# A change to a kernel

A Trainium2 kernel in raw Bass. Each change is traced through the code before it is run; then its result is given, and at the end why.

## The inputs

From the reference program:

~~~python
kernel_name = 'mk_vit_tower_d2_tok_img512_r4_68f498'
~~~

The reference program's inputs, by name, type and shape:

~~~text
x: float32 [64, 3, 64, 64]
L0_tok_W: float32 [128, 768]
L0_tok_b: float32 [128]
L0_attn_W_in: float32 [512, 128]
L0_attn_b_in: float32 [512]
L0_attn_W_out: float32 [128, 256]
L0_attn_b_out: float32 [128]
L0_ffn_Wg: float32 [128, 8]
L0_ffn_W1: float32 [8, 128, 128]
L0_ffn_b1: float32 [8, 128]
L0_ffn_W2: float32 [8, 128, 128]
L0_ffn_b2: float32 [8, 128]
L0_ffn_gamma: float32 [8, 128]
L0_ffn_beta: float32 [8, 128]
L1_attn_Wq: float32 [8, 128, 128]
L1_attn_bq: float32 [8, 128]
L1_attn_Wk: float32 [8, 128, 128]
L1_attn_bk: float32 [8, 128]
L1_attn_Wv: float32 [8, 128, 128]
L1_attn_bv: float32 [8, 128]
L1_attn_Wo: float32 [1024, 128]
L1_ffn_gate_w: float32 [8, 128]
L1_ffn_biases: float32 [8]
L1_ffn_w1: float32 [8, 128, 256]
L1_ffn_w3: float32 [8, 128, 256]
L1_ffn_w2: float32 [8, 256, 128]
L1_ffn_sw1: float32 [128, 256]
L1_ffn_sw3: float32 [128, 256]
L1_ffn_sw2: float32 [256, 128]
~~~

## The kernel

This version passes the check below. Parts that the changes do not touch are left out, as marked.

~~~python
import math
import concourse.bass as bass
from concourse import mybir
from contextlib import ExitStack
ALU = mybir.AluOpType
ACT = mybir.ActivationFunctionType
AX = mybir.AxisListType
F32 = mybir.dt.float32
F32R = mybir.dt.float32r
BF16 = mybir.dt.bfloat16
U32 = mybir.dt.uint32
I32 = mybir.dt.int32
P = 128
D = 128
TOK = 1024
NT = TOK // P
HALVES = 2
HT = NT // HALVES
# ... lines 19 to 21 left out
HG = 2
E0 = 8
E1 = 9
NH = 8
# ... lines 26 to 29 left out
LOW = 32
B2_ROWS = P
def build(nc, t, out):
    with ExitStack() as ctx:
        def sb(name, shape, dt=F32):
            return ctx.enter_context(nc.sbuf_tensor(name, shape, dt))
        def sem(name):
            return ctx.enter_context(nc.semaphore(name))
        bank = [ctx.enter_context(nc.psum_tensor(f"bank{i}", [P, 512], F32)) for i in range(8)]
# ... lines 39 to 42 left out
        tok_b, gru_bo, m1_bias = rows[:, 0:D], rows[:, D:2 * D], rows[:, 2 * D:2 * D + E0]
        smalls = sb("smalls", [P, 4 + 3 * NH + 3 * E0])
        gru_b = smalls[:, 0:4]
        att_b = smalls[:, 4:4 + 3 * NH].rearrange("p (a n) -> p a n", n=NH)
# ... lines 47 to 50 left out
        wkT, wvT, wo, wqT = (att_w[:, i] for i in range(4))
        m0_w1 = sb("m0_w1", [P, E0, P])
        m0_w2 = sb("m0_w2", [P, E0, D])
        m0_b2 = sb("m0_b2", [B2_ROWS, D])
# ... lines 55 to 58 left out
        ident = sb("ident", [P, P])
        ones = sb("ones", [P, P])
# ... lines 61 to 67 left out
        iota8 = sb("iota8", [P, NT, E0])
# ... lines 69 to 73 left out
        gru_bh = sb("gru_bh", [P, HG])
        GH = sb("GH", [P, NH, D], F32R)
        GL = sb("GL", [P, NH, D], F32R)
        U = sb("U", [P, NH, D])
# ... lines 78 to 84 stand in the diff
        w2c = sb("w2c", [P, E0, D])
        b2_mean = sb("b2_mean", [B2_ROWS, 1])
        b2c = sb("b2c", [B2_ROWS, D])
        b2H = sb("b2H", [B2_ROWS, D], F32R)
        b2p = sb("b2p", [B2_ROWS, D])
# ... lines 90 to 95 left out
        h = sb("h", [P, NT, D])
        hb = sb("hb", [P, NT, D])
        stats = sb("stats", [P, NT, 6])
# ... lines 99 to 104 stand in the diff
        xL = sb("xL", [P, TOK], F32R)
        gru = sb("gru", [P, 4 * HG, HC])
        gf = gru[:, 0:HG]
        gz = gru[:, HG:2 * HG]
        gs = gru[:, 2 * HG:3 * HG]
        gh = [gru[:, 3 * HG:4 * HG], x_place[:, 6 * HC:(6 + HG) * HC].rearrange("p (a c) -> p a c", c=HC)]
        qT = att_w[:, :, :, :].rearrange("p a n d -> p (a n d)").rearrange("p (n c) -> p n c", c=HC)
        zT = [x_place[:, 0:NH * HC].rearrange("p (n c) -> p n c", c=HC), gru[:]]
# ... lines 113 to 132 stand in the diff
        der_all = [x_place[:, (8 + i) * HC:(9 + i) * HC].rearrange("p (a d) -> p a d", d=D) for i in range(2)]
# ... lines 134 to 140 left out
        x_ld = [sem(f"x_ld{i}") for i in range(NT)]
# ... lines 142 to 152 left out
        m0_b2_ld = sem("m0_b2_ld")
        b2_zero = sem("b2_zero")
        gru_hb = sem("gru_hb")
# ... lines 156 to 158 left out
        dve_step = sem("dve_step")
        act_step = sem("act_step")
        tok_mm = sem("tok_mm")
# ... lines 162 to 167 stand in the diff
        xl_rdy = sem("xl_rdy")
        xt_rdy = sem("xt_rdy")
        gru_split = sem("gru_split")
        gru_mm = sem("gru_mm")
        gru_sig = sem("gru_sig")
        gru_cand = sem("gru_cand")
        gru_scan = sem("gru_scan")
        gru_out = sem("gru_out")
        gru_ev = sem("gru_ev")
# ... lines 177 to 184 stand in the diff
        b2_parts = sem("b2_parts")
        b2x_rdy = sem("b2x_rdy")
        w2c_rdy = sem("w2c_rdy")
        gate_mm = sem("gate_mm")
# ... lines 189 to 194 stand in the diff
        h_mm = sem("h_mm")
# ... lines 196 to 204 left out
        bt_rdy = sem("bt_rdy")
# ... lines 206 to 219 left out
        av_mm = sem("av_mm")
        av_hb = sem("av_hb")
        av_ev = sem("av_ev")
# ... lines 223 to 234 left out
        def half(a, hf):
            return a[:, hf * HT:(hf + 1) * HT]
        def cols(hf):
            return slice(hf * HC, (hf + 1) * HC)
        def v3(ap, n):
            return ap.rearrange("p (a b) -> p a b", b=n)
# ... lines 241 to 246 stand in the diff
            if u == U1 - 1 and i >= 2:
                return bank[0]
            return bank[6 + (u % 2 if u >= E1 else 0)]
# ... lines 250 to 281 left out
        def _(g):
            steps = [0]
            def step(ins):
                steps[0] += 1
                ins.then_inc(pool_step, 1)
                g.wait_ge(pool_step, steps[0])
# ... lines 288 to 302 left out
            for at, own, other in ((0, first, second), (LOW, second, first)):
                step(g.memset(own_img[at:at + 1, own], 1.0))
                step(g.memset(other_img[at:at + 1, other], MASKED))
            step(g.iota(iota_i[:], pattern=[[0, NT], [1, E0]], base=0, channel_multiplier=0))
            g.tensor_copy(iota8[:], iota_i[:]).then_inc(consts, 1)
# ... lines 308 to 313 stand in the diff
            step(g.tensor_tensor(gruH[:], gru_w[:], zero[:].broadcast_to([P, 4 * P]), ALU.add))
            g.tensor_tensor(gruL[:], gru_w[:], gruH[:].bitcast(F32), ALU.subtract).then_inc(gru_split, 1)
            def split_w1(e):
                g.wait_ge(w1_ld, 16)
                g.tensor_tensor(w1H[:, e], m0_w1[:, e], zero[:].broadcast_to([P, P]), ALU.add).then_inc(w1_high, 1)
                g.wait_ge(w1_high, e + 1)
                g.tensor_tensor(w1L[:, e], m0_w1[:, e], w1H[:, e].bitcast(F32), ALU.subtract).then_inc(w1_rdy, 1)
            def derived_low(i, high, low):
                g.wait_ge(der_hi, i + 1)
                g.tensor_tensor(low, der_all[i], high.bitcast(F32), ALU.subtract).then_inc(der_lo, 1)
# ... lines 324 to 329 left out
            def gru_bias(hf):
                g.wait_ge(rows_ld, 16)
                g.wait_ge(xn_rdy, hf + 1)
                g.tensor_tensor(half(hb, hf), half(h, hf), gru_bo.unsqueeze(1).broadcast_to([P, HT, D]),
# ... lines 334 to 353 stand in the diff
                g.wait_ge(u_rdy, u + 1)
                if u % E0:
                    g.wait_ge(added, u)
                g.tensor_tensor(half(h, hf), half(h, hf), uu[:, u % 2], ALU.add).then_inc(added, 1)
            def add_betas(hf, after):
# ... lines 359 to 384 stand in the diff
            root(5, 1)
# ... lines 386 to 392 stand in the diff
                g.wait_ge(w13_high, e + 1)
                g.tensor_tensor(low, m1_w13[:, e], high.bitcast(F32), ALU.subtract).then_inc(w13_rdy, 1)
            def att_bias(hf):
                g.wait_ge(small_ev, 2)
                g.tensor_tensor(half(hb, hf), half(h, hf), att_ob[:].unsqueeze(1).broadcast_to([P, HT, D]),
                                ALU.add).then_inc(av_hb, 1)
# ... lines 399 to 413 stand in the diff
            act.dma_start(rows[:], t["rows"].unsqueeze(0).broadcast_to([P, 2 * D + E0])).then_inc(rows_ld, 16)
            act.dma_start(smalls[:], t["smalls"]).then_inc(smalls_ld, 16)
            act.wait_ge(b2_zero, 1)
            for row in (0, LOW):
                act.dma_start(m0_b2[row:row + E0, :], t["m0_b2"]).then_inc(m0_b2_ld, 16)
            act.dma_start(m0_beta[:], t["m0_beta"]).then_inc(beta_ld, 16)
# ... lines 420 to 425 stand in the diff
            def gru_sigmoids(hf, c):
                act.wait_ge(gru_mm, HG * hf + c + 1)
                if hf:
                    act.wait_ge(gru_scan, c + 1)
                act.activation(gf[:, c], bank[2 + c][:], ACT.Sigmoid, bias=gru_bn[:, c:c + 1], scale=-1.0)
                act.activation(gz[:, c], bank[2 + c][:], ACT.Sigmoid, bias=gru_b[:, 2 + c:3 + c])
                act.activation(gs[:, c], bank[c][:], ACT.Sigmoid, bias=gru_b[:, c:c + 1]).then_inc(gru_sig, 1)
            def derived_out(i, high):
                act.wait_ge(der_mm, i + 1)
                ins = act.activation(high, v3(bank[5 + i % 2][:], D), ACT.Copy)
                if i < DERIVED:
                    ins = act.activation(der_all[i], v3(bank[5 + i % 2][:], D), ACT.Copy)
                ins.then_inc(der_hi, 1)
            def w2_mean_of(e):
                return act.activation(w2c[:, e], m0_w2[:, e], ACT.Copy, scale=-1.0 / D, accum_out=w2_mean[:, e:e + 1])
# ... lines 441 to 468 stand in the diff
                act.wait_ge(h_mm, u + 1)
                if u >= 2:
                    act.wait_ge(y_mm, u - 1)
                act.activation(hid0[:, u % 2], bank[4 + u % 2][:], ACT.Relu,
                               bias=m0_b1[:, u % E0:u % E0 + 1]).then_inc(hid_rdy, 1)
# ... lines 474 to 481 left out
            def deviation(u):
# ... lines 483 to 485 left out
                act.activation(sd[:, u % 4], ss[:, u % 4], ACT.Sqrt, scale=1.0 / D,
                               bias=eps_c[:, 0:1]).then_inc(sd_rdy, 1)
            act.wait_ge(act_step, 1)
            relu(0)
            w2_centre(0)
            relu(1)
            w2_centre(1)
            act.wait_ge(small_mm, 3)
            act.activation(att_small[:, NH:3 * NH], bank[3][:, 0:2 * NH], ACT.Copy).then_inc(small_ev, 1)
            act.preload_act_table(ACT.Sqrt)
            square(0)
            w2_centre(2)
            relu(2)
            square(1)
            w2_centre(3)
            for u in range(U0):
# ... lines 502 to 518 stand in the diff
                if i == 0 and hf:
                    act.wait_ge(s_mm, 2)
                act.activation(qT[:, i], bank[Q_BANKS[(NH * hf + i) % 3]][:], ACT.Identity,
                               bias=att_small[:, i:i + 1]).then_inc(q_ev, 1)
            def exps(hf, tp):
                act.wait_ge(s_sub, 2 * hf + tp + 1)
                act.activation(score_q[:, tp], score_q[:, tp], ACT.Exp, scale=SCALE).then_inc(s_exp, 1)
# ... lines 526 to 552 left out
            def silu(q):
                act.wait_ge(a_mm, q + 1)
                if q >= 3:
                    act.wait_ge(hid1_rdy, q - 2)
# ... lines 557 to 562 stand in the diff
                    whole(7, 1)
        @blk.tensor
        def _(pe):
            def three(dst, lh, ll, rh, rl):
# ... lines 567 to 569 left out
            def transposes(n, hf):
                pe.wait_ge(xn_rdy, n + 1)
                if n:
                    pe.wait_ge(xl_rdy, n)
                if n > 2:
                    pe.wait_ge(xt_rdy, n - 2)
                for i in range(HT):
                    ins = pe.transpose(bank[7][:, i * P:(i + 1) * P], xn[:, hf, i], ident[:])
                ins.then_inc(xt_mm, 1)
            def x_ready(n):
# ... lines 580 to 588 stand in the diff
                for c in range(KC):
# ... lines 590 to 592 left out
            def gru_in(hf):
                x_ready(hf)
                for c in range(HG):
                    if hf:
                        pe.wait_ge(gru_sig, c + 1)
                        pe.wait_ge(gru_cand, c + 1)
                    for b in (c, 2 + c):
                        ins = three(bank[b][:], gruH[:, b * P:(b + 1) * P], gruL[:, b * P:(b + 1) * P],
                                    xH[:, cols(hf)], xL[:, cols(hf)])
                    ins.then_inc(gru_mm, 1)
            def gru_project(hf):
# ... lines 604 to 610 stand in the diff
                    if i % 2:
                        ins.then_inc(gru_out, 1)
            def derive(i, left, right):
                if i >= 2:
                    pe.wait_ge(der_hi, i - 1)
                for k in range(4):
                    n = 4 * (i % 2) + k
# ... lines 618 to 650 stand in the diff
                e, hf = u % E0, u // E0
# ... lines 652 to 654 left out
                three(bank[4 + u % 2][:], w1H[:, e], w1L[:, e], xH[:, cols(hf)], xL[:, cols(hf)]).then_inc(h_mm, 1)
            def w2_product(u):
                e = u % E0
                pe.wait_ge(hid_rdy, u + 1)
# ... lines 659 to 664 stand in the diff
                    ins = pe.matmul(y0(u)[:, i * D:(i + 1) * D], hid0[:, u % 2, i * P:(i + 1) * P], w2c[:, e],
                                    start=False, stop=i == HT - 1, skip_group_check=True)
# ... lines 667 to 674 stand in the diff
                pe.wait_ge(gT_ev, hf + 1)
                pe.wait_ge(beta_ld, 16)
                for i in range(HT):
                    ins = pe.matmul(bank[6][:, i * D:(i + 1) * D], gT[:, hf, i * P:(i + 1) * P], m0_beta[:],
                                    start=True, stop=True)
                ins.then_inc(beta_mm, 1)
            transposes(2, 0)
            pe.wait_ge(gru_sig, 2 * HG)
            for n in range(NH):
# ... lines 684 to 697 stand in the diff
                if u + 2 < U0:
                    if u + 2 == E0:
# ... lines 700 to 719 stand in the diff
# ... lines 720 to 722 left out
                    three(bank[Q_BANKS[n % 3]][:], GH[:, i], GL[:, i],
                          xH[:, cols(hf)], xL[:, cols(hf)]).then_inc(q_mm, 1)
            def r_project(hf):
                pe.wait_ge(xt_rdy, HALVES + hf + 1)
                if hf:
                    pe.wait_ge(r_ev, hf)
                else:
                    pe.wait_ge(bt_rdy, 2)
# ... lines 731 to 769 left out
            def project(hf, i):
# ... lines 771 to 777 stand in the diff
                ins.then_inc(av_mm, 1)
            x_ready(4)
            pe.wait_ge(der_lo, DERIVED)
            pe.wait_ge(u_rdy, U0 - 2)
# ... lines 782 to 832 left out
            pe.wait_ge(av_ev, 2 * HALVES)
            w13_products(1)
# ... lines 835 to 841 stand in the diff
                if u + 2 < U1:
                    if u + 2 == E1:
                        x_ready(7)
                        pe.wait_ge(gate_ev, 4)
                    w13_products(u + 2)
        @blk.vector
        def _(v):
            steps = [0]
            def step(ins):
# ... lines 851 to 860 stand in the diff
                    ins = v.bn_stats(stats[:, i], h[:, i])
                step(ins)
                for i in range(hf * HT, (hf + 1) * HT):
                    ins = v.bn_aggr(mv[:, i], stats[:, i])
                step(ins)
                variances(hf)
            def normalise(n, hf):
                v.wait_ge(ln_rstd, n + 1)
                if n >= 2:
                    v.wait_ge(xt_mm, n - 1)
                for i in range(HT):
                    ti = hf * HT + i
                    ins = v.tensor_scalar(xn[:, hf, i], h[:, ti], mv[:, ti, 0:1], rstd[:, ti:ti + 1],
                                          ALU.subtract, ALU.mult)
                ins.then_inc(xn_rdy, 1)
            def low_part(n, hf):
                v.wait_ge(xh_rdy, n + 1)
                v.tensor_tensor(xL[:, cols(hf)], bank[7][:], xH[:, cols(hf)].bitcast(F32),
                                ALU.subtract).then_inc(xl_rdy, 1)
            def residual(hf, banks, made, per_two, biased, taken, meanwhile=None):
# ... lines 881 to 899 left out
            step(v.tensor_scalar(gru_bn[:], gru_b[:, 2:4], -1.0, None, ALU.mult))
            step(v.tensor_scalar(gru_bh[:], gru_b[:, 0:2], 0.5, None, ALU.add))
            v.wait_ge(consts, 1)
            for row0 in (0, LOW):
# ... lines 904 to 932 stand in the diff
                                       ALU.add, ALU.max).then_inc(gru_cand, 1)
            def scan(hf, c):
                v.wait_ge(gru_cand, HG * hf + c + 1)
# ... lines 936 to 988 stand in the diff
                v.tensor_copy(gT[:, hf], bank[6][0:E0, :]).then_inc(gT_ev, 1)
            def betas_out(hf):
                v.wait_ge(beta_mm, hf + 1)
                v.tensor_copy(half(hb, hf), v3(bank[6][:], D)).then_inc(bt_rdy, 1)
            def weigh(u):
                e, hf, k = u % E0, u // E0, u % 2
                v.wait_ge(sd_rdy, u + 1)
                v.reciprocal(inv[:, k], sd[:, u % 4]).then_inc(inv_rdy, 1)
                v.wait_ge(inv_rdy, u + 1)
                v.tensor_tensor(coef[:, k], inv[:, k], comb0[:, e, hf * HT:(hf + 1) * HT], ALU.mult).then_inc(cf_rdy, 1)
# ... lines 999 to 1001 left out
                for i in range(HT):
                    ins = v.scalar_tensor_tensor(uu[:, k, i], y0(u)[:, i * D:(i + 1) * D], coef[:, k, i:i + 1],
# ... lines 1004 to 1021 stand in the diff
                if u == 6:
                    gates(1)
# ... lines 1024 to 1036 stand in the diff
            v.wait_ge(h_done, 3)
            half_stats(1)
            def query_constants(hf):
                v.wait_ge(small_ev, 3)
                v.wait_ge(r_mm, hf + 1)
                v.tensor_tensor(rr[:, hf], v3(bank[6][:, 0:HT * NH], NH),
                                att_small[:, 2 * NH:3 * NH].unsqueeze(1).broadcast_to([P, HT, NH]),
                                ALU.add).then_inc(r_ev, 1)
                v.wait_ge(r_ev, hf + 1)
            def less_maximum(hf, tp, meanwhile=None):
                m = 2 * hf + tp
                v.wait_ge(s_mm, m + 1)
# ... lines 1049 to 1058 stand in the diff
                v.tensor_tensor(score_q[:, tp], score_q[:, tp], row[:, 1].unsqueeze(2).broadcast_to([P, 2 * NH, BLK]),
                                ALU.subtract).then_inc(s_sub, 1)
# ... lines 1061 to 1071 left out
            normalise(5, 1)
# ... lines 1073 to 1085 stand in the diff
            def gated(u, chunks=range(2)):
                for c in chunks:
# ... lines 1088 to 1092 left out
                    v.tensor_tensor(hid1[:, u % 2, c], sa[:, r], bank[3 + r][:], ALU.mult).then_inc(hid1_rdy, 1)
            def accumulate(u):
# ... lines 1095 to 1097 left out
                for i in range(HT):
# ... lines 1099 to 1102 left out
                    ti = hf * HT + i
# ... lines 1104 to 1107 left out
                ins.then_inc(acc_rdy, 1)
# ... lines 1109 to 1121 stand in the diff
                step(ins)
                for i in range(hf * HT, (hf + 1) * HT):
# ... lines 1124 to 1158 stand in the diff
                    biased_best(1)
                if u == 7:
                    sigmoid_gates(1)
# ... lines 1162 to 1199 left out
~~~

## The check

Each version is built for the chip and then run in the instruction-level simulator with its race detector on. The run must end, and the outputs must be finite and agree with the reference within bounds. A version can fail by a data race, a semaphore race, a deadlock, NaN or inf, wrong values, a read of memory that it has not written, or a refusal by the build. The simulator fills memory that was never written with NaN and refuses most reads of bytes that still belong to an earlier tile. The race detector takes semaphore waits and drains, with what follows from them, as order. Queue order serves between TensorE's matmuls and transposes, except in the row-tile case below; on another engine it does not order a compute instruction's write after an earlier compute instruction's read, whatever the distance. It also counts as data races, when nothing orders them, two engines on one PSUM bank and 32-partition quadrant, reads included; two matmuls from different row tiles of one tiling mode into one bank and quadrant; and two Pool instructions in which different Q7 cores both read or both write the same 16 partitions, the cores being counted from each operand's start partition. A wait on an engine's compute instruction covers its earlier compute instructions. Most reads of SBUF or PSUM bytes last written under another tensor's name are refused, padding included.

## Change 1, to the kernel above

~~~diff
--- before.py
+++ after.py
@@ -78,7 +78,6 @@
         bqk = sb("bqk", [P, NH])
         att_small = sb("att_small", [P, 3 * NH])
         att_ob = sb("att_ob", [P, D])
-        ob_row = sb("ob_row", [1, D])
         w1H = sb("w1H", [P, E0, P], F32R)
         w1L = sb("w1L", [P, E0, P], F32R)
         w2_mean = sb("w2_mean", [P, E0])
@@ -99,6 +98,8 @@
         mv = sb("mv", [P, NT, 2])
         ve = sb("ve", [P, NT])
         rstd = sb("rstd", [P, NT])
+        nmean = sb("nmean", [P, NT])
+        shift = sb("shift", [P, NT])
         xn = sb("xn", [P, HALVES, HT, D])
         xT = sb("xT", [P, TOK])
         xH = sb("xH", [P, TOK], F32R)
@@ -113,20 +114,18 @@
         rr = sb("rr", [P, HALVES, HT, NH])
         pT = sb("pT", [P, 2, 2 * NH, BLK])
         score_q = sb("score_q", [P, 2, 2 * NH, BLK])
-        row = sb("row", [P, 4, 2 * NH])
-        lg = sb("lg", [P, NT, E0])
+        row = bank[0][:, 0:8 * NH].rearrange("p (a n) -> p a n", n=2 * NH)
         lgb = sb("lgb", [P, NT, E0])
         top = sb("top", [P, NT, 8])
         topb = sb("topb", [P, NT, 8])
         idx = sb("idx", [P, NT, 8], U32)
-        idf = sb("idf", [P, NT, 2])
         gw2 = sb("gw2", [P, NT, 2])
-        gsum = sb("gsum", [P, 2, NT])
+        ginv = sb("ginv", [P, NT])
         gwt = sb("gwt", [P, NT, 2])
         eq = sb("eq", [P, NT, E0])
+        first_w = sb("first_w", [P, NT, E0])
         comb0 = sb("comb0", [P, E0, NT])
         comb1 = sb("comb1", [P, E1, NT])
-        combt = sb("combt", [P, NT, E0])
         hid0 = x_place[:, 0:2 * HC].rearrange("p (a c) -> p a c", c=HC)
         gT = x_place[0:E0, 2 * HC:4 * HC].rearrange("p (a c) -> p a c", c=HC)
         uu = x_place[:, 4 * HC:6 * HC].rearrange("p (a i d) -> p a i d", a=2, d=D)
@@ -162,6 +161,7 @@
         tok_ev = sem("tok_ev")
         ln_var = sem("ln_var")
         ln_rstd = sem("ln_rstd")
+        ln_shift = sem("ln_shift")
         xn_rdy = sem("xn_rdy")
         xt_mm = sem("xt_mm")
         xh_rdy = sem("xh_rdy")
@@ -177,8 +177,6 @@
         der_mm = sem("der_mm")
         der_hi = sem("der_hi")
         der_lo = sem("der_lo")
-        ob_mm = sem("ob_mm")
-        ob_ev = sem("ob_ev")
         small_mm = sem("small_mm")
         small_ev = sem("small_ev")
         bqk_rdy = sem("bqk_rdy")
@@ -189,6 +187,7 @@
         gate_ev = sem("gate_ev")
         gate_dif = sem("gate_dif")
         gate_exp = sem("gate_exp")
+        comb1_rdy = sem("comb1_rdy")
         comb_rdy = sem("comb_rdy")
         w1_high = sem("w1_high")
         w1_rdy = sem("w1_rdy")
@@ -241,6 +240,7 @@
         DERIVED, AHEAD = 2, 3
         Q_BANKS, Z_BANKS = (4, 5, 1), (4, 5, 6, 7)
         U0, U1 = HALVES * E0, HALVES * E1
+        ON_ACT = (0, 1, 2, 3, 7)
         def y0(u):
             return bank[u % 3]
         def y1(u, i):
@@ -308,6 +308,9 @@
             def root(n, hf):
                 g.wait_ge(ln_var, n + 1)
                 g.tensor_tensor(half(rstd, hf), half(ve, hf), expo[:], ALU.pow).then_inc(ln_rstd, 1)
+                if n in ON_ACT:
+                    g.wait_ge(ln_rstd, n + 1)
+                    g.tensor_tensor(half(shift, hf), half(nmean, hf), half(rstd, hf), ALU.mult).then_inc(ln_shift, 1)
             g.wait_ge(smalls_ld, 16)
             g.tensor_tensor(bqk[:], att_b[:, 0], att_b[:, 1], ALU.mult).then_inc(bqk_rdy, 1)
             g.wait_ge(gru_w_ld, 16)
@@ -334,20 +337,20 @@
                                 ALU.add).then_inc(gru_hb, 1)
             root(0, 0)
             gru_bias(0)
+            split_w1(0)
+            root(1, 1)
+            split_w1(1)
+            split_w1(2)
+            root(2, 0)
+            gru_bias(1)
             g.wait_ge(b2_parts, 1)
             g.tensor_tensor(b2x[:], b2p[:].unsqueeze(1).broadcast_to([B2_ROWS, E0, D]),
                             pick[:].unsqueeze(2).broadcast_to([B2_ROWS, E0, D]), ALU.mult).then_inc(b2x_rdy, 1)
-            split_w1(0)
-            root(1, 1)
-            gru_bias(1)
-            split_w1(1)
-            root(2, 0)
-            g.wait_ge(xn_rdy, 3)
-            split_w1(2)
-            split_w1(3)
-            split_w1(4)
+            for e in range(3, E0):
+                split_w1(e)
+            derived_low(0, GH[:, 0:4], GL[:, 0:4])
             gate_power(0, 0, 1)
-            split_w1(5)
+            derived_low(1, GH[:, 4:8], GL[:, 4:8])
             root(3, 1)
             def add_unit(u):
                 hf = u // E0
@@ -359,26 +362,16 @@
                 g.wait_ge(bt_rdy, hf + 1)
                 g.wait_ge(added, after)
                 g.tensor_tensor(half(h, hf), half(h, hf), half(hb, hf), ALU.add).then_inc(h_done, 1)
-            add_unit(0)
-            split_w1(6)
-            add_unit(1)
-            split_w1(7)
-            for u in range(2, 5):
+            for u in range(6):
                 add_unit(u)
             gate_power(1, 1, 1)
-            add_unit(5)
             add_betas(0, 6)
             g.wait_ge(h_done, 1)
             for u in range(6, 9):
                 add_unit(u)
             root(4, 0)
-            add_unit(9)
-            add_unit(10)
-            derived_low(0, GH[:, 0:4], GL[:, 0:4])
-            add_unit(11)
-            add_unit(12)
-            derived_low(1, GH[:, 4:8], GL[:, 4:8])
-            add_unit(13)
+            for u in range(9, 14):
+                add_unit(u)
             add_betas(1, 14)
             g.wait_ge(h_done, 2)
             add_unit(14)
@@ -386,7 +379,9 @@
             def split_w13(e):
                 high, low = w13[e]
                 g.wait_ge(m1_ld, 16 * 2)
-                if e >= 6:
+                if e in (4, 5):
+                    g.wait_ge(h_mm, U0)
+                if e in (6, 7):
                     g.wait_ge(q_mm, HALVES * NH)
                 g.tensor_tensor(high, m1_w13[:, e], zero[:].unsqueeze(2).broadcast_to([P, 4, P]),
                                 ALU.add).then_inc(w13_high, 1)
@@ -399,15 +394,11 @@
             g.wait_ge(xn_rdy, 6)
             att_bias(0)
             att_bias(1)
-            split_w13(0)
-            split_w13(1)
-            split_w13(2)
-            split_w13(3)
+            for e in range(E1):
+                split_w13(e)
             root(6, 0)
             root(7, 1)
             gate_power(2, 0, 2)
-            for e in range(4, E1):
-                split_w13(e)
             gate_power(3, 1, 2)
         @blk.scalar
         def _(act):
@@ -420,6 +411,15 @@
             def high_part(n, hf):
                 act.wait_ge(xt_mm, n + 1)
                 act.activation(xH[:, cols(hf)], bank[7][:], ACT.Copy).then_inc(xh_rdy, 1)
+            def normalise(n, hf):
+                act.wait_ge(ln_shift, ON_ACT.index(n) + 1)
+                if n >= 2:
+                    act.wait_ge(xt_mm, n - 1)
+                for i in range(HT):
+                    ti = hf * HT + i
+                    ins = act.activation(xn[:, hf, i], h[:, ti], ACT.Identity, bias=shift[:, ti:ti + 1],
+                                         scale=rstd[:, ti:ti + 1])
+                ins.then_inc(xn_rdy, 1)
             def whole(n, hf):
                 act.wait_ge(xl_rdy, n + 1)
                 act.activation(xT[:, cols(hf)], bank[7][:], ACT.Copy).then_inc(xt_rdy, 1)
@@ -441,28 +441,28 @@
             def w2_centre(e):
                 act.activation(w2c[:, e], m0_w2[:, e], ACT.Identity, bias=w2_mean[:, e:e + 1]).then_inc(w2c_rdy, 1)
             act.preload_act_table(ACT.Sigmoid)
+            normalise(0, 0)
             high_part(0, 0)
             act.wait_ge(smalls_ld, 16)
             act.wait_ge(dve_step, 1)
             gru_sigmoids(0, 0)
             gru_sigmoids(0, 1)
+            derived_out(0, GH[:, 0:4])
+            normalise(1, 1)
+            derived_out(1, GH[:, 4:8])
+            act.wait_ge(small_mm, 2)
+            act.activation(att_small[:, 0:NH], bank[7][:, 0:NH], ACT.Copy).then_inc(small_ev, 1)
+            act.activation(att_ob[:], bank[7][:, D:2 * D], ACT.Copy).then_inc(small_ev, 1)
             high_part(1, 1)
-            derived_out(0, GH[:, 0:4])
-            act.wait_ge(ob_mm, 1)
-            act.activation(ob_row[:], bank[4][0:1, 2 * D:3 * D], ACT.Copy).then_inc(ob_ev, 1)
-            act.wait_ge(small_mm, 1)
-            act.activation(att_small[:, 0:NH], bank[6][:, 0:NH], ACT.Copy).then_inc(small_ev, 1)
             act.wait_ge(w2_ld, 16)
             for e in range(E0):
                 ins = w2_mean_of(e)
             ins.then_inc(act_step, 1)
-            gru_sigmoids(1, 0)
-            gru_sigmoids(1, 1)
-            act.wait_ge(small_mm, 2)
-            act.activation(att_ob[:], bank[4][:, D:2 * D], ACT.Copy).then_inc(small_ev, 1)
-            derived_out(1, GH[:, 4:8])
             derived_out(2, U[:, 0:4])
             derived_out(3, U[:, 4:8])
+            gru_sigmoids(1, 0)
+            normalise(2, 0)
+            gru_sigmoids(1, 1)
             high_part(2, 0)
             whole(2, 0)
             def relu(u):
@@ -502,17 +502,19 @@
                 deviation(u)
                 if u + 3 < U0:
                     relu(u + 3)
+                if u == 3:
+                    high_part(3, 1)
+                if u == 4:
+                    whole(3, 1)
+                if u == 12:
+                    high_part(4, 0)
                 if u + 2 < U0:
                     square(u + 2)
                 if u + 4 < E0:
                     w2_centre(u + 4)
                 if u == 1:
-                    high_part(3, 1)
-                if u == 3:
-                    whole(3, 1)
-                if u == 11:
-                    high_part(4, 0)
-                if u == 13:
+                    normalise(3, 1)
+                if u == 14:
                     whole(4, 0)
             def q_out(hf, i):
                 act.wait_ge(q_mm, NH * hf + i + 1)
@@ -557,6 +559,8 @@
                 act.activation(sa[:, q % 3], bank[q % 3][:], ACT.Silu).then_inc(silu_rdy, 1)
             for q in range(2 * U1):
                 silu(q)
+                if q == 1:
+                    normalise(7, 1)
                 if q == 11:
                     high_part(7, 1)
                 if q == 13:
@@ -580,9 +584,7 @@
                 pe.wait_ge(xl_rdy, n + 1)
             pe.wait_ge(tok_ld, 16)
             pe.wait_ge(consts, 1)
-            for i in range(NT):
-                if i == NT - 1:
-                    transposes(0, 0)
+            def tokens(i):
                 pe.wait_ge(x_ld[i], 16)
                 if i >= 2:
                     pe.wait_ge(tok_ev, i - 1)
@@ -604,7 +606,7 @@
                 pe.wait_ge(gru_scan, HG * (hf + 1))
                 pe.wait_ge(gru_o_ld, 16)
                 for i in range(HT):
-                    dst = bank[7][:]
+                    dst = bank[7 if hf else 4][:]
                     for c in range(HG):
                         ins = pe.matmul(dst[:, i * D:(i + 1) * D], gh[hf][:, c, i * P:(i + 1) * P], gru_wo[:, c],
                                         start=c == 0, stop=c == HG - 1)
@@ -618,33 +620,36 @@
                     ins = pe.matmul(bank[5 + i % 2][:, k * D:(k + 1) * D], left[:, n], right[:, n],
                                     start=True, stop=True)
                 ins.then_inc(der_mm, 1)
+            for i in range(NT - 2):
+                tokens(i)
+            transposes(0, 0)
+            tokens(NT - 2)
             pe.wait_ge(gru_split, 1)
             gru_in(0)
+            tokens(NT - 1)
             pe.wait_ge(att_qk_ld, 16 * 2)
             pe.wait_ge(tok_ev, NT)
             derive(0, wqT, wkT)
-            transposes(1, 1)
             pe.wait_ge(smalls_ld, 16)
+            for n in range(NH):
+                ins = pe.matmul(bank[7][:, n:n + 1], wkT[:, n], att_b[:, 0, n:n + 1], start=True, stop=True)
+            ins.then_inc(small_mm, 1)
+            derive(1, wqT, wkT)
             pe.wait_ge(att_vo_ld, 16 * 2)
             for n in range(NH):
-                ins = pe.matmul(bank[4][0:1, 2 * D:3 * D], att_b[:, 2, n:n + 1], wo[:, n], start=n == 0,
-                                stop=n == NH - 1)
-            ins.then_inc(ob_mm, 1)
-            for n in range(NH):
-                ins = pe.matmul(bank[6][:, n:n + 1], wkT[:, n], att_b[:, 0, n:n + 1], start=True, stop=True)
+                ins = pe.matmul(bank[7][:, D:2 * D], att_b[:, 2, n:n + 1].broadcast_to([P, P]), wo[:, n],
+                                start=n == 0, stop=n == NH - 1)
             ins.then_inc(small_mm, 1)
-            gru_in(1)
-            pe.wait_ge(ob_ev, 1)
-            pe.matmul(bank[4][:, D:2 * D], ones[0:1, :], ob_row[:], start=True, stop=True).then_inc(small_mm, 1)
+            pe.wait_ge(small_ev, 2)
+            transposes(1, 1)
             gru_project(0)
-            pe.wait_ge(small_ev, 1)
-            derive(1, wqT, wkT)
             derive(2, wvT, wo)
             derive(3, wvT, wo)
+            gru_in(1)
             def logits(n, hf, weights):
                 pe.wait_ge(xt_rdy, n - 1)
                 for i in range(hf * HT, (hf + 1) * HT):
-                    ins = pe.matmul(bank[6 + n // 6][:, i * E0:(i + 1) * E0], xT[:, i * P:(i + 1) * P], weights,
+                    ins = pe.matmul(bank[6 if n == 2 else 7][:, i * E0:(i + 1) * E0], xT[:, i * P:(i + 1) * P], weights,
                                     start=True, stop=True)
                 ins.then_inc(gate_mm, 1)
             def w1_product(u):
@@ -659,6 +664,8 @@
                 pe.wait_ge(w2c_rdy, e + 1)
                 if u >= 3:
                     pe.wait_ge(u_rdy, u - 2)
+                else:
+                    pe.wait_ge(gru_cand, min(HG + 1 + u, 2 * HG))
                 pe.matmul(v3(y0(u)[:], D), ones_r[:], b2x[:, e:e + 1].broadcast_to([B2_ROWS, HT, D]),
                           start=True, stop=False, skip_group_check=True)
                 for i in range(HT):
@@ -667,8 +674,12 @@
                 ins.then_inc(y_mm, 1)
             def gates_across(hf):
                 pe.wait_ge(comb_rdy, hf + 1)
-                for i in range(HT):
-                    ins = pe.matmul(bank[6][0:E0, i * P:(i + 1) * P], combt[:, hf * HT + i], ident[:],
+                if hf:
+                    pe.wait_ge(bt_rdy, hf)
+                else:
+                    pe.wait_ge(gate_ev, 1)
+                for i in range(HT):
+                    ins = pe.matmul(bank[6][0:E0, i * P:(i + 1) * P], comb0[:, :, hf * HT + i], ident[:],
                                     start=True, stop=True)
                 ins.then_inc(gT_mm, 1)
             def betas(hf):
@@ -684,14 +695,11 @@
                 pe.matmul(bank[3][:, n:n + 1], wqT[:, n], att_b[:, 1, n:n + 1], start=True, stop=True)
             pe.wait_ge(bqk_rdy, 1)
             pe.matmul(bank[3][:, NH:2 * NH], ones[:], bqk[:], start=True, stop=True).then_inc(small_mm, 1)
-            pe.wait_ge(small_ev, 2)
             x_ready(2)
             w1_product(0)
             pe.wait_ge(der_hi, 4)
             logits(2, 0, m0_gate)
             w1_product(1)
-            pe.wait_ge(xt_rdy, 1)
-            gru_project(1)
             pe.wait_ge(b2x_rdy, 1)
             for u in range(U0):
                 w2_product(u)
@@ -700,20 +708,21 @@
                         x_ready(3)
                     w1_product(u + 2)
                 if u == 1:
+                    pe.wait_ge(xt_rdy, 1)
+                    gru_project(1)
+                if u == 2:
                     gates_across(0)
-                if u == 3:
-                    transposes(3, 1)
                 if u == 4:
                     betas(0)
+                    pe.wait_ge(gru_ev, 2 * HALVES)
+                    transposes(3, 1)
                 if u == 6:
-                    pe.wait_ge(bt_rdy, 1)
                     logits(3, 1, m0_gate)
-                if u == 9:
+                if u == 10:
+                    gates_across(1)
+                if u == 13:
+                    betas(1)
                     pe.wait_ge(gate_ev, 2)
-                    gates_across(1)
-                if u == 12:
-                    betas(1)
-                if u == 13:
                     transposes(4, 0)
             def q_project(hf, heads):
                 for i in heads:
@@ -771,7 +780,7 @@
                 pe.wait_ge(z_ev, 4 * (2 * hf + i // 2 + 1))
                 if hf and i == 0:
                     pe.wait_ge(s_ev, 3)
-                dst = bank[(2 if i < 2 else 6) if hf else i // 2][:]
+                dst = bank[(2 if i < 2 else 6) if hf else 1][:]
                 for n in range(NH):
                     ins = pe.matmul(dst[:, i * D:(i + 1) * D], zT[hf][:, n, i * P:(i + 1) * P], U[:, n],
                                     start=n == 0, stop=n == NH - 1)
@@ -835,7 +844,7 @@
             for u in range(U1):
                 w2_products(u)
                 if u == 3:
-                    pe.wait_ge(gate_ev, 3)
+                    pe.wait_ge(comb1_rdy, 1)
                     transposes(7, 1)
                 if u == 5:
                     logits(7, 1, m1_gate)
@@ -851,10 +860,8 @@
                 steps[0] += 1
                 ins.then_inc(dve_step, 1)
                 v.wait_ge(dve_step, steps[0])
-            def tile_stats(i):
-                step(v.bn_stats(stats[:, i], h[:, i]))
-                step(v.bn_aggr(mv[:, i], stats[:, i]))
             def variances(hf):
+                v.tensor_scalar(half(nmean, hf), half(mv, hf)[:, :, 0], -1.0, None, ALU.mult)
                 v.tensor_scalar(half(ve, hf), half(mv, hf)[:, :, 1], EPS, None, ALU.add).then_inc(ln_var, 1)
             def half_stats(hf):
                 for i in range(hf * HT, (hf + 1) * HT):
@@ -904,29 +911,25 @@
                 ins = v.tensor_copy(pick[row0:row0 + BLK, :], ident[row0:row0 + BLK, row0:row0 + E0])
             step(ins)
             v.wait_ge(rows_ld, 16)
-            for i in range(NT):
-                if i == NT - 1:
-                    low_part(0, 0)
+            def tokens_out(i):
                 v.wait_ge(tok_mm, i + 1)
                 v.tensor_tensor(h[:, i], bank[4 + i % 2][:, 0:D], tok_b, ALU.add).then_inc(tok_ev, 1)
                 v.wait_ge(tok_ev, i + 1)
-                tile_stats(i)
-                if i == 1:
-                    v.wait_ge(m0_b2_ld, 16 * 2)
-                    step(v.tensor_reduce(b2_mean[:], m0_b2[:], AX.X, ALU.add))
-                    step(v.tensor_scalar(b2_mean[:], b2_mean[:], 1.0 / D, None, ALU.mult))
-                    step(v.tensor_scalar(b2c[:], m0_b2[:], b2_mean[:], None, ALU.subtract))
-                    step(v.tensor_copy(b2H[:], b2c[:]))
-                    v.tensor_copy(b2p[0:LOW, :], b2H[0:LOW, :].bitcast(F32))
-                    v.tensor_tensor(b2p[LOW:2 * LOW, :], b2c[LOW:2 * LOW, :], b2H[LOW:2 * LOW, :].bitcast(F32),
-                                    ALU.subtract).then_inc(b2_parts, 1)
-                if i == HT - 1:
-                    variances(0)
-                if i == HT:
-                    normalise(0, 0)
-                if i == NT - 1:
-                    variances(1)
-            normalise(1, 1)
+                step(v.bn_stats(stats[:, i], h[:, i]))
+            def aggregate(hf):
+                for i in range(hf * HT, (hf + 1) * HT):
+                    ins = v.bn_aggr(mv[:, i], stats[:, i])
+                step(ins)
+                variances(hf)
+            def centred_b2():
+                v.wait_ge(m0_b2_ld, 16 * 2)
+                step(v.tensor_reduce(b2_mean[:], m0_b2[:], AX.X, ALU.add))
+                step(v.tensor_scalar(b2_mean[:], b2_mean[:], 1.0 / D, None, ALU.mult))
+                step(v.tensor_scalar(b2c[:], m0_b2[:], b2_mean[:], None, ALU.subtract))
+                step(v.tensor_copy(b2H[:], b2c[:]))
+                v.tensor_copy(b2p[0:LOW, :], b2H[0:LOW, :].bitcast(F32))
+                v.tensor_tensor(b2p[LOW:2 * LOW, :], b2c[LOW:2 * LOW, :], b2H[LOW:2 * LOW, :].bitcast(F32),
+                                ALU.subtract).then_inc(b2_parts, 1)
             def candidate(hf, c):
                 v.wait_ge(gru_sig, HG * hf + c + 1)
                 v.scalar_tensor_tensor(gs[:, c], bank[c][:], gru_bh[:, c:c + 1], gs[:, c],
@@ -936,53 +939,56 @@
                 v.memset(gf[:, c].rearrange("p (b s) -> p b s", s=SEQ)[:, :, 0:1], 0.0)
                 step(v.tensor_tensor(gz[:, c], gz[:, c], gs[:, c], ALU.mult))
                 v.tensor_tensor_scan(gh[hf][:, c], gf[:, c], gz[:, c], 0.0, ALU.mult, ALU.add).then_inc(gru_scan, 1)
-            candidate(0, 0)
-            scan(0, 0)
+            for i in range(NT):
+                if i == NT - 2:
+                    low_part(0, 0)
+                if i == NT - 1:
+                    candidate(0, 0)
+                    scan(0, 0)
+                tokens_out(i)
+                if i == 0:
+                    centred_b2()
+                if i == HT - 1:
+                    aggregate(0)
+            aggregate(1)
             candidate(0, 1)
+            scan(0, 1)
             low_part(1, 1)
-            scan(0, 1)
-            residual(0, [bank[7], bank[7]], gru_out, 1, gru_hb, gru_ev)
+            residual(0, [bank[4], bank[4]], gru_out, 1, gru_hb, gru_ev)
             candidate(1, 0)
-            normalise(2, 0)
+            low_part(2, 0)
             scan(1, 0)
-            low_part(2, 0)
-            candidate(1, 1)
-            scan(1, 1)
-            def one_hots(hf, write):
-                step(v.tensor_copy(half(idf, hf), half(idx, hf)[:, :, 0:2]))
-                for k in range(2):
-                    step(v.tensor_tensor(half(eq, hf), half(iota8, hf),
-                                         half(idf, hf)[:, :, k:k + 1].broadcast_to([P, HT, E0]), ALU.is_equal))
-                    write(k)
-            def weight(hf, k):
-                return half(gw2, hf)[:, :, k:k + 1].broadcast_to([P, HT, E0])
+            def scratch(b, at, n):
+                return v3(bank[b][:, at:at + HT * n], n)
+            def combine(hf, b, w, out_comb):
+                idf, second_w = scratch(b, 136, 2), scratch(b, 144, E0)
+                one, cb = half(eq, hf), half(first_w, hf)
+                step(v.tensor_copy(idf, half(idx, hf)[:, :, 0:2]))
+                step(v.tensor_tensor(one, half(iota8, hf), idf[:, :, 0:1].broadcast_to([P, HT, E0]), ALU.is_equal))
+                step(v.tensor_tensor(cb, one, w[:, :, 0:1].broadcast_to([P, HT, E0]), ALU.mult))
+                step(v.tensor_tensor(one, half(iota8, hf), idf[:, :, 1:2].broadcast_to([P, HT, E0]), ALU.is_equal))
+                step(v.tensor_tensor(second_w, one, w[:, :, 1:2].broadcast_to([P, HT, E0]), ALU.mult))
+                return v.tensor_tensor(out_comb, cb.rearrange("p i e -> p e i"),
+                                       second_w.rearrange("p i e -> p e i"), ALU.add)
             def two_best(hf):
                 v.wait_ge(gate_mm, hf + 1)
-                v.tensor_copy(half(lg, hf), v3(bank[6][:, hf * HT * E0:(hf + 1) * HT * E0], E0)).then_inc(gate_ev, 1)
-                v.wait_ge(gate_ev, hf + 1)
-                for i in range(hf * HT, (hf + 1) * HT):
-                    ins = v.max(top[:, i], lg[:, i])
+                lg = v3(bank[6 + hf][:, hf * HT * E0:(hf + 1) * HT * E0], E0)
+                for i in range(HT):
+                    ins = v.max(top[:, hf * HT + i], lg[:, i])
                 step(ins)
                 v.tensor_tensor(half(gwt, hf)[:, :, 0:1], half(top, hf)[:, :, 1:2], half(top, hf)[:, :, 0:1],
                                 ALU.subtract).then_inc(gate_dif, 1)
-                for i in range(hf * HT, (hf + 1) * HT):
-                    ins = v.max_index(idx[:, i], top[:, i], lg[:, i])
-                step(ins)
+                for i in range(HT):
+                    ins = v.max_index(idx[:, hf * HT + i], top[:, hf * HT + i], lg[:, i])
+                ins.then_inc(gate_ev, 1)
+                v.wait_ge(gate_ev, hf + 1)
             def gates(hf):
                 v.wait_ge(gate_exp, hf + 1)
-                w = half(gw2, hf)
-                step(v.tensor_scalar(w[:, :, 0], w[:, :, 1], 1.0, None, ALU.add))
+                w = scratch(3, 128, 2)
+                step(v.tensor_scalar(w[:, :, 0], half(gw2, hf)[:, :, 1], 1.0, None, ALU.add))
                 step(v.reciprocal(w[:, :, 0], w[:, :, 0]))
-                step(v.tensor_tensor(w[:, :, 1], w[:, :, 1], w[:, :, 0], ALU.mult))
-                def write(k):
-                    if k == 0:
-                        step(v.tensor_tensor(half(combt, hf), half(eq, hf), weight(hf, 0), ALU.mult))
-                    else:
-                        step(v.tensor_tensor(half(eq, hf), half(eq, hf), weight(hf, 1), ALU.mult))
-                        step(v.tensor_tensor(half(combt, hf), half(combt, hf), half(eq, hf), ALU.add))
-                one_hots(hf, write)
-                v.tensor_copy(comb0[:, :, hf * HT:(hf + 1) * HT],
-                              half(combt, hf).rearrange("p i e -> p e i")).then_inc(comb_rdy, 1)
+                step(v.tensor_tensor(w[:, :, 1], half(gw2, hf)[:, :, 1], w[:, :, 0], ALU.mult))
+                combine(hf, 3, w, comb0[:, :, hf * HT:(hf + 1) * HT]).then_inc(comb_rdy, 1)
                 v.wait_ge(comb_rdy, hf + 1)
             def gates_out(hf):
                 v.wait_ge(gT_mm, hf + 1)
@@ -1004,18 +1010,20 @@
                                                  m0_gamma[:, e], ALU.mult, ALU.mult)
                 ins.then_inc(u_rdy, 1)
             two_best(0)
+            candidate(1, 1)
+            scan(1, 1)
             gates(0)
-            residual(1, [bank[7], bank[7]], gru_out, 1, gru_hb, gru_ev)
             v.wait_ge(gamma_ld, 16)
             v.wait_ge(small_ev, 3)
             for u in range(U0):
                 weigh(u)
                 if u == 0:
+                    residual(1, [bank[7], bank[7]], gru_out, 1, gru_hb, gru_ev)
+                if u == 1:
                     gates_out(0)
-                    normalise(3, 1)
-                if u == 2:
+                if u == 3:
                     low_part(3, 1)
-                if u == 3:
+                if u == 4:
                     betas_out(0)
                 if u == 5:
                     two_best(1)
@@ -1024,13 +1032,12 @@
                 if u == 8:
                     v.wait_ge(added, E0)
                     half_stats(0)
-                if u == 9:
+                if u == 10:
+                    normalise(4, 0)
                     gates_out(1)
-                    normalise(4, 0)
-                if u == 11:
+                if u == 13:
+                    low_part(4, 0)
                     betas_out(1)
-                if u == 12:
-                    low_part(4, 0)
             v.wait_ge(added, U0 - 1)
             v.wait_ge(u_rdy, U0)
             v.tensor_tensor(half(h, 1), half(h, 1), uu[:, (U0 - 1) % 2], ALU.add).then_inc(h_done, 1)
@@ -1049,10 +1056,10 @@
                 v.transpose(score_q[:, tp].rearrange("p n b -> p (n b)"), bank[2 + tp][:]).then_inc(s_ev, 1)
                 v.wait_ge(s_ev, m + 1)
                 step(v.tensor_reduce(row[:, 0], score_q[:, tp], AX.X, ALU.max))
+                if meanwhile:
+                    meanwhile()
                 if tp == 0 and hf == 0:
                     query_constants(0)
-                if meanwhile:
-                    meanwhile()
                 r = rr[:, hf, 2 * tp:2 * tp + 2].rearrange("p i n -> p (i n)")
                 step(v.tensor_tensor(row[:, 0], row[:, 0], r, ALU.add))
                 step(v.tensor_tensor(row[:, 1], row[:, 0], r, ALU.subtract))
@@ -1073,13 +1080,13 @@
             less_maximum(0, 0, lambda: low_part(5, 1))
             less_maximum(0, 1)
             probabilities(0, 0)
+            query_constants(1)
             probabilities(0, 1)
-            query_constants(1)
             less_maximum(1, 0)
             less_maximum(1, 1)
             probabilities(1, 0)
             probabilities(1, 1)
-            residual(0, [bank[0], bank[1]], av_mm, 2, av_hb, av_ev)
+            residual(0, [bank[1], bank[1]], av_mm, 2, av_hb, av_ev)
             normalise(6, 0)
             low_part(6, 0)
             residual(1, [bank[2], bank[6]], av_mm, 2, av_hb, av_ev)
@@ -1109,13 +1116,12 @@
             def biased_best(hf):
                 n = HALVES + hf
                 v.wait_ge(gate_mm, n + 1)
-                v.tensor_copy(half(lg, hf), v3(bank[7][:, hf * HT * E0:(hf + 1) * HT * E0], E0)).then_inc(gate_ev, 1)
+                lg = v3(bank[7][:, hf * HT * E0:(hf + 1) * HT * E0], E0)
+                step(v.tensor_tensor(half(lgb, hf), lg, m1_bias.unsqueeze(1).broadcast_to([P, HT, E0]), ALU.add))
+                for i in range(HT):
+                    ins = v.max(top[:, hf * HT + i], lg[:, i])
+                ins.then_inc(gate_ev, 1)
                 v.wait_ge(gate_ev, n + 1)
-                step(v.tensor_tensor(half(lgb, hf), half(lg, hf), m1_bias.unsqueeze(1).broadcast_to([P, HT, E0]),
-                                     ALU.add))
-                for i in range(hf * HT, (hf + 1) * HT):
-                    ins = v.max(top[:, i], lg[:, i])
-                step(ins)
                 v.tensor_scalar(half(gwt, hf), half(top, hf)[:, :, 0:2], -1.0, None, ALU.mult).then_inc(gate_dif, 1)
                 for i in range(hf * HT, (hf + 1) * HT):
                     ins = v.max(topb[:, i], lgb[:, i])
@@ -1124,35 +1130,25 @@
                     ins = v.max_index(idx[:, i], topb[:, i], lgb[:, i])
                 step(ins)
             def sigmoid_gates(hf):
-                w = half(gw2, hf)
+                w, total, inverse = scratch(7, 128, 2), bank[7][:, 208:208 + HT], half(ginv, hf)
                 v.wait_ge(gate_exp, HALVES + hf + 1)
-                step(v.tensor_scalar(w, w, 1.0, None, ALU.add))
+                step(v.tensor_scalar(w, half(gw2, hf), 1.0, None, ALU.add))
                 step(v.reciprocal(w, w))
-                step(v.tensor_reduce(half(gsum[:, 0], hf), w, AX.X, ALU.add))
-                step(v.reciprocal(half(gsum[:, 1], hf), half(gsum[:, 0], hf)))
-                step(v.tensor_tensor(w, w, half(gsum[:, 1], hf).unsqueeze(2).broadcast_to([P, HT, 2]), ALU.mult))
-                def write(k):
-                    if k == 0:
-                        step(v.tensor_tensor(half(lg, hf), half(eq, hf), weight(hf, 0), ALU.mult))
-                    else:
-                        step(v.tensor_tensor(half(eq, hf), half(eq, hf), weight(hf, 1), ALU.mult))
-                        step(v.tensor_tensor(comb1[:, 1:E1, hf * HT:(hf + 1) * HT],
-                                             half(lg, hf).rearrange("p i e -> p e i"),
-                                             half(eq, hf).rearrange("p i e -> p e i"), ALU.add))
-                one_hots(hf, write)
+                step(v.tensor_reduce(total, w, AX.X, ALU.add))
+                step(v.reciprocal(inverse, total))
+                step(v.tensor_tensor(w, w, inverse.unsqueeze(2).broadcast_to([P, HT, 2]), ALU.mult))
+                combine(hf, 7, w, comb1[:, 1:E1, hf * HT:(hf + 1) * HT]).then_inc(comb1_rdy, 1)
+                v.wait_ge(comb1_rdy, hf + 1)
             step(v.memset(comb1[:, 0], 1.0))
             gated(0, [0])
-            normalise(7, 1)
+            biased_best(0)
             gated(0, [1])
+            sigmoid_gates(0)
             gated(1)
             for u in range(U1):
                 accumulate(u)
-                if u == 0:
-                    biased_best(0)
                 if u + 2 < U1:
                     gated(u + 2)
-                if u == 0:
-                    sigmoid_gates(0)
                 if u == 3:
                     low_part(7, 1)
                 if u == 6:
~~~

### Trace

**1. Hunks in diff order.**
- `ob_row` goes; `nmean`, `shift` [P, 8] arrive.
- `row` moves from SBUF to `bank[0][:, 0:64]`. `lg`, `idf`, `gsum`, `combt` go; `ginv`, `first_w` arrive.
- Semaphores: `ln_shift` and `comb1_rdy` arrive, `ob_mm` and `ob_ev` go. `ON_ACT` lists normalisations 0, 1, 2, 3, 7.
- Pool: `root` adds a shift product; the `split_w1`, `derived_low`, `add_unit` and `split_w13` order changes.
- Scalar: own `normalise`; `derived_out`, `small_ev`, high and whole parts reordered.
- Tensor: `tokens(i)`; `gru_project(0)` to bank 4; small products to bank 7; `logits` banks 6/7; a `gru_cand` wait for early `y0`; gates read from `comb0`; `project` hf 0 to bank 1.
- Vector: `tokens_out`, `aggregate`, `centred_b2`; `combine` with scratch in bank 3 or 7; `two_best` and `biased_best` read logits from PSUM; reordered unit loop.

**2. Shift chain.** `variances` writes `nmean`, then `ve` with `ln_var`; a wait on the later instruction covers the earlier one. Pool's `root` waits `ln_var`, writes `rstd`, waits `ln_rstd`, writes `shift`. The scalar engine waits `ln_shift` at `ON_ACT.index(n) + 1`: 1, 2, 3, 4 for n = 0..3 and 5 for n = 7. The increments come in that order. `h*rstd + (-mean*rstd)` is the same normalisation, so values hold.

**3. PSUM operand legality.** The Trainium skill's PSUM page allows a Vector instruction one tensor input from PSUM; a second reads as zeros. In `combine`: `iota8` (SBUF) against `idf` (PSUM); `one` (SBUF) times `w` (PSUM); `cb` (SBUF) plus `second_w` (PSUM). In `gates`: `gw2` (SBUF) times `w[:, :, 0]` (PSUM). In `sigmoid_gates` the last product is `w` (PSUM) times `inverse`, which is `ginv` in SBUF. `row[:, 0]` meets `r` from SBUF. Each printed instruction has at most one. Scratch columns are 128..135, 136..143, 144..175 and 208..211: no overlap, all fp32.

**4. Does the start-up deadlock?** PE issues tokens 0..5, `transposes(0, 0)`, token 6, `gru_in(0)`, token 7. Vector does `tokens_out` 0..5, `low_part(0, 0)`, `tokens_out(6)` after it with `candidate(0, 0)` before `tokens_out(7)`. `transposes(0, 0)` needs `xn_rdy` 1, from the scalar engine after `aggregate(0)` at i = 3 and `root(0, 0)`. `gru_in(0)` needs `xl_rdy` 1, given before token 6 is taken. `candidate(0, 0)` needs `gru_sig` 1, from `gru_in(0)`. Token 7 waits `tok_ev` 6, already given. No cycle.

**5. Bank 7 small products.** They follow `gru_in(0)`, whose `x_ready(0)` waits `xl_rdy` 1, so scalar and vector readers of bank 7 are finished. `pe.wait_ge(small_ev, 2)` comes before `transposes(1, 1)` overwrites the bank. Ordered. `gru_project(0)` into bank 4 follows `tok_ev` 8, and `residual(0)` reads it before `x_ready(2)` lets `w1_product(0)` write there.

**6. Middle of the run.** Vector's `residual(1)` after `weigh(0)` needs `gru_out` 4, from `gru_project(1)` after `w2_product(1)`. That product needs `hid_rdy` 2 and `gru_cand` 4, neither of which needs the residual. `root(3, 1)` follows on Pool, then scalar `normalise(3, 1)` at u = 1, then `transposes(3, 1)` at PE u = 4. The scalar `high_part(3, 1)` at u = 3 comes after `relu(6)`, which needs `w1_product(6)`; that is issued at PE u = 4 before the transposes. It goes round.

**7. Bank 3 as scratch in `gates(0)`.** This bank had no Vector writer here before. Who else uses it? `gru_in(1)` c = 1 writes it and `gru_sigmoids(1, 1)` reads it; then PE, after `gru_sig` 4, writes columns 0..15 (`wqT` products and `ones[:], bqk[:]`), incrementing `small_mm` to 3. The scalar engine reads them:
`act.activation(att_small[:, NH:3 * NH], bank[3][:, 0:2 * NH], ACT.Copy).then_inc(small_ev, 1)`, giving `small_ev` 3.
Different columns of one bank and the same quadrants still count as a conflict, by the check and by the PSUM page's collision rule.

**8. Is the PE write ordered before the scratch?** Vector's `two_best(0)` waits `gate_mm` 1. PE issues `logits(2, 0, m0_gate)` after the small products, so their writes are covered.

**9. Is the scalar read ordered before the scratch?** Vector's order is `two_best(0)`, `candidate(1, 1)`, `scan(1, 1)`, `gates(0)`, `v.wait_ge(gamma_ld, 16)`, `v.wait_ge(small_ev, 3)`. The one wait on that read stands after `gates(0)`, whose first write is `step(v.tensor_scalar(w[:, :, 0], half(gw2, hf)[:, :, 1], 1.0, ...))` into bank 3 columns 128..135.
Could an earlier wait carry the order?
- `gate_mm` 1: `logits` waits `xt_rdy` 1, from scalar `whole(2, 0)`, which precedes the `att_small` read in the scalar queue.
- `gru_sig` 4: `gru_sigmoids(1, 1)`, earlier still.
- `gate_exp` 1: Pool's `gate_power(0, 0, 1)` follows `derived_low(0)`, which needs `der_hi` 1, again earlier. The body of `gate_power` is left out.

Scalar order is `whole(2, 0)`, `relu(0)`, `w2_centre(0)`, `relu(1)`, `w2_centre(1)`, then the bank 3 read. `relu(1)` waits `h_mm` 2, from `w1_product(1)`, which PE issues after `logits`. So the read depends on work behind the logits, while `gates(0)` depends only on the logits and before. Nothing printed orders the two, in either direction: the read waits for nothing from `gates(0)` either. This is a scalar read and vector accesses on one bank and quadrant, unordered.

**10. Remaining places.** `gates(1)` at u = 6 comes after `small_ev` 3, so it is clean. `row` in bank 0 follows `weigh(15)`; the later `w13_products` lines are partly hidden. `project` hf 0 in bank 1 for both pairs depends on the body of `residual`, left out, which is also called with `[bank[7], bank[7]]`. `gates_across(0)` writes bank 6 after `gate_ev` 1, the last logit read. `biased_best(0)` reads bank 7, and `transposes(7, 1)` waits `comb1_rdy` 1, after the scratch ends.

**11. Weighing.** No printed cycle, illegal operand or unwritten read turned up. The bank 3 conflict of step 9 lacks an order on every schedule and comes early, ahead of the attention places whose lines are hidden. The forecast is a data race reported between the scalar `att_small` read of bank 3 and Vector's scratch in `gates(0)`; the chief doubt is an unseen wait in `gate_power`.

Verdict before the run: it fails with a data race (chance of passing: 10 in 100).

### Result

The version failed with a data race.

~~~text
PsumBankConflict: PSUM bank conflict (core 0): DVE WRITE(bank3) and the earlier Activation READ(bank3) both use PSUM bank 3, partitions 0-31, and nothing orders them: the earlier instruction is Activation instruction #54 and engine DVE is only synchronized with Activation instructions through #49.
Prior Instruction I-384 : ACT Activation wait:S[small_mm]>=3 out=[dt.float32@att_small_set+8:[[24, 128], [1, 16]]] in=[dt.float32@bank3_set:[[512, 128], [1, 16]], 0, 1, 0] func=ActivationFunctionType.Copy  update:S[small_ev]++1
Current Instruction I-2122 : DVE TensorScalarPtr wait:S[gate_exp]>=1 out=[dt.float32@bank3_set+128:[[512, 128], [2, 4]]] in=[dt.float32@gw2_set+1:[[16, 128], [2, 4]], 1] op0=AluOpType.add reverse0=False op1=AluOpType.bypass reverse1=False apply_transpose=False is_tensor_scalar_addr=False is_scalar_tensor_tensor=False is_tensor_tensor_scan=False negate_second_output=False  update:S[dve_step]++1
~~~

## Trying a fix

Step 9 found this. Activation #54 is the `att_small` read of bank 3; DVE, ordered only through #49, writes columns 128 onward in `gates(0)` before its wait for `small_ev` 3. That wait must come first. `w2_products(9)` uses bank 7 behind `gate_ev` 4, which does not cover `sigmoid_gates(1)`; the body of `w2_products` is left out and may already wait long enough.

~~~diff
--- before.py
+++ after.py
@@ -843,4 +843,6 @@
             w13_products(1)
             for u in range(U1):
+                if u == E1:
+                    pe.wait_ge(comb1_rdy, 2)
                 w2_products(u)
                 if u == 3:
@@ -1013,7 +1015,7 @@
             candidate(1, 1)
             scan(1, 1)
+            v.wait_ge(small_ev, 3)
             gates(0)
             v.wait_ge(gamma_ld, 16)
-            v.wait_ge(small_ev, 3)
             for u in range(U0):
                 weigh(u)
~~~

The moved wait orders the scalar read before every bank 3 scratch access; that read needs `w1_product(1)` and `relu(1)`, not `gates(0)`. The wait for `comb1_rdy` 2 orders the scratch before unit 9's products; Vector reaches it after `accumulate(7)` and `gated(9)`, already supplied by then, so no cycle shows. The remaining doubt is a later fault in the bank 0 rows or the bank 1 projection, whose neighbours are left out. Chance of passing: 77 in 100.

The patched version passed the check.

The pass confirms that waiting for `small_ev` 3 before `gates(0)` cures the reported conflict; the patched version was not run on a chip. `gates(0)` gives up its overlap with `relu(1)`, `w2_centre(1)` and the scalar read. The `comb1_rdy` 2 wait was not tested alone: `gate_ev` 4 indeed does not cover the scratch, but the body of `w2_products` is left out and may already wait long enough, so the printed lines and runs do not tell whether the hunk is needed or is extra order.

## Why change 1 failed

The deciding rule is the check's one on two engines in one PSUM bank and quadrant, reads included; disjoint columns do not help. Before the change `gates` worked in SBUF (`half(gw2, hf)`, `combt`), so the late wait left nothing in bank 3 exposed.

A chip would be harmed whenever the accesses coincide: the Trainium skill's PSUM page measured `PSUM_COLLISION` for ScalarE against VectorE, with reads mostly returning wrong data. Not run on a chip.

The trace in hindsight. Step 9 decided it, and it holds: it compared the scalar read's place with what `gate_mm`, `gru_sig` and `gate_exp` carry.

The message settles the doubt about the left-out body of `gate_power`: its wait brings Vector no further than Activation #49. Step 10 rested partly on left-out lines, the `residual` body behind `project` in bank 1 and parts of `w13_products`. The patched version leaves these places as they are and passes. Step 10 followed bank 7 only as far as `transposes(7, 1)`; the later pair, `sigmoid_gates(1)` and `w2_products(9)`, it did not weigh. No run reported that pair.

To carry over. When scratch moves from SBUF into a PSUM bank, list every other engine's access to that bank in the same quadrants, other columns included. An access that comes before the scratch must be covered by a wait ahead of the first scratch access, not just somewhere later in the same queue. An access that comes after the scratch must itself be ordered after the last scratch access.
